# A change to a kernel

A Trainium2 kernel in raw Bass. Each change is traced through the code before it is run; then its result is given, and at the end why.

## The inputs

From the reference program:

~~~python
kernel_name = 'mk_cond_resid_d4_seqx_r8_6dbbe5'
~~~

The reference program's inputs, by name, type and shape:

~~~text
x: float32 [32, 32, 256]
cond_2048: float32 [32, 256]
L0_cond_coupling: float32 [256, 256]
L0_cond_bias: float32 [256]
L1_cond_W_ih: float32 [256, 768]
L1_cond_W_hh: float32 [256, 768]
L1_cond_b_ih: float32 [768]
L1_cond_b_hh: float32 [768]
L3_cond_rms_weight: float32 [256]
L3_cond_Wk: float32 [256, 256]
L3_cond_Wo: float32 [256, 256]
L3_cond_ln_gamma: float32 [256]
L3_cond_ln_beta: float32 [256]
~~~

## The kernel

This version passes the check below. Parts that the changes do not touch are left out, as marked.

~~~python
from contextlib import ExitStack
import numpy as np
import concourse.bass as bass
from concourse import mybir
F32 = mybir.dt.float32
BF16 = mybir.dt.bfloat16
F16 = mybir.dt.float16
I32 = mybir.dt.int32
ALU = mybir.AluOpType
ACT = mybir.ActivationFunctionType
AX_X = mybir.AxisListType.X
P = 128
B, T, N = 32, 32, 256
R = N // P
J = 4
W = R * B
TILES = B // 4
FIRST = 3
HALFWAY = 14
PEEL = 3
NBLK = 8
EPS = 1e-6
DT, EPSN, ALPHA, BETA, CLAMP = 0.01, 0.08, 0.7, 0.8, 20.0
C = 0.5 * DT
SHIFT = ALPHA / BETA
# ... lines 26 to 38 left out
PU = 2 * PNC[4]
K_ID, K_FEAT, K_IND, K_BD, K_HALF, K_END = 0, 128, 130, 162, 178, 182
def constants():
    k = np.zeros((P, K_END), np.float32)
    k[:, K_ID:K_ID + P] = np.eye(P)
    p = np.arange(P)
    for r in range(R):
        k[:, K_FEAT + r] = -(P * r + p)
    k[p, K_IND + (p // T) * NBLK + (p % T) // (T // NBLK)] = 1
    k[p, K_BD + p // NBLK] = 1
    k[:, K_HALF:K_HALF + 4] = -0.5
    bsel = np.zeros((P, P), np.float32)
    for part in range(3):
        for j in range(J):
            for s in range(2):
                bsel[32 * part + 2 * j + s, 32 * j:32 * j + 32] = 1
    return k, bsel
def build(nc, x, cond, coupling, l0_bias, w_ih, w_hh, b_ih, b_hh, rms_w, wk, wo, gamma, beta, konst, kbsel, out):
    with ExitStack() as ctx:
        def sb(name, shape, dt=F32):
            return ctx.enter_context(nc.sbuf_tensor(name, shape, dt))
        def ps(name, shape, dt=F32):
            return ctx.enter_context(nc.psum_tensor(name, shape, dt))
        def sem(name):
            return ctx.enter_context(nc.semaphore(name))
        kon = sb("kon", [P, K_END])
        bselw = sb("bselw", [P, P])
        bselb = sb("bselb", [P, P], BF16)
        coup = sb("coup", [P, R, N])
        cmax = sb("cmax", [P, 3])
        unit = sb("unit", [P, 4])
        w_hi = sb("w_hi", [P, R, R, P], F16)
        w_lo = sb("w_lo", [P, R, R, P], F16)
        condn = sb("condn", [B + 1, N])
        condT = sb("condT", [P, W])
        xfirst = sb("xfirst", [B, FIRST, N])
        xn = sb("xn", [P, TILES, N])
        xT = sb("xT", [P, T, W])
        drv = sb("drv", [P, T, W])
        drv3 = sb("drv3", [P, T, W])
        lb = sb("lb", [P, R])
# ... lines 80 to 99 left out
        lin4 = sb("lin4", [P, 2, W])
        linf = sb("linf", [P, 3, W])
        q1f = sb("q1f", [P, W])
        wih = sb("wih", [P, R, 3, N])
        whh = sb("whh", [P, R, 3, N])
        bsrc = sb("bsrc", [P, 4, 64])
        bres = sb("bres", [8, N])
        bprt = sb("bprt", [8, N], BF16)
        bmov = sb("bmov", [P, N], BF16)
# ... lines 109 to 122 left out
        ixb = sb("ixb", [P, B * N])
        dist = sb("dist", [P, R, N])
        hat = sb("hat", [P, B * R * N])
        wkn = sb("wkn", [P, 2, N])
        won = sb("won", [P, 2, N])
        wkT = sb("wkT", [P, 2, N])
        woT = sb("woT", [P, 2, N])
        rmsb = sb("rmsb", [P, N])
        qvb = sb("qvb", [P, N])
        qk = sb("qk", [P, N])
        gam = sb("gam", [P, N])
        bet = sb("bet", [P, N])
        x3 = xn
        x3b = drv[:, :, :].rearrange("p t w -> p (t w)").rearrange("p (g n) -> p g n", g=TILES)
        blk = sb("blk", [P, 2, N])
        blkT = sb("blkT", [P, 2, 2, P])
# ... lines 139 to 157 left out
        p_l0 = ps("p_l0", [P, 512])
        p_gru = [ps(f"p_gru{i}", [P, 512]) for i in range(2)]
        p_x = ps("p_x", [P, 512])
        p_x3 = ps("p_x3", [P, 4, 2, N])
        scratch = nc.dram_tensor("grid_scratch", [B, N], F32, kind="Internal").ap()
        ident = kon[:, K_ID:K_ID + P]
        coupT = (p_gru[0], p_x)
        ld_coup, ld_cond, ld_kon = sem("ld_coup"), sem("ld_cond"), sem("ld_kon")
        ld_grid, ld_ih, ld_hh, ld_bias, ld_att, ld_kb = sem("ld_grid"), sem("ld_ih"), sem("ld_hh"), sem("ld_bias"), sem("ld_att"), sem("ld_kb")
        ld_x = [sem(f"ld_x{i}") for i in range(2)]
        ld_first, ld_ix = sem("ld_first"), sem("ld_ix")
        zeroed, grid_step, grid_ready, grid_out = sem("zeroed"), sem("grid_step"), sem("grid_ready"), sem("grid_out")
        cmax_ready, cmax_psum, unit_ready, unit_step = (
            sem("cmax_ready"), sem("cmax_psum"), sem("unit_ready"), sem("unit_step"))
        coupT_psum, w_hi_ready, w_hi_act, w_ready, condT_psum, start_ready = (
            sem("coupT_psum"), sem("w_hi_ready"), sem("w_hi_act"), sem("w_ready"), sem("condT_psum"), sem("start_ready"))
        xT_psum, first_psum, first_ready, xT_ready, dbias_ready, drv_ready = (
            sem("xT_psum"), sem("first_psum"), sem("first_ready"), sem("xT_ready"), sem("dbias_ready"), sem("drv_ready"))
        part_ready, rest_ready, bias_ready, bias_act, qk_ready = sem("part_ready"), sem("rest_ready"), sem("bias_ready"), sem("bias_act"), sem("qk_ready")
        q_ready, q_kept, clipped, t_hi_ready, t_ready, t_lo_ready = (
            sem("q_ready"), sem("q_kept"), sem("clipped"), sem("t_hi_ready"), sem("t_ready"), sem("t_lo_ready"))
# ... lines 179 to 185 left out
        rn_ready, pre_ready, un_ready, hB_ready, hT_ready = (
            sem("rn_ready"), sem("pre_ready"), sem("un_ready"), sem("hB_ready"), sem("hT_ready"))
        dist_ready, hat_ready, mix_ready = sem("dist_ready"), sem("hat_ready"), sem("mix_ready")
        wT_psum, wT_ready = sem("wT_psum"), sem("wT_ready")
        x3_psum, x3_act, x3_dve, x3b_ready = sem("x3_psum"), sem("x3_act"), sem("x3_dve"), sem("x3b_ready")
        blk_psum, blk_ready, blkT_psum, blkT_ready = sem("blk_psum"), sem("blk_ready"), sem("blkT_psum"), sem("blkT_ready")
        key_psum, val_psum, val_ready, ss_ready, sc_ready, ms_ready, rs_ready, score_ready = (
# ... lines 193 to 198 left out
        LIN = ["pa", "l3", "pb", "l4a", "lfb", "l4b", "pc", "lfc", "pd"]
        def lin_count(t, name):
            return len(LIN) * t + LIN.index(name) + 1
        q_of = {1: q1, 2: q2, 3: q3, 4: q4h}
        q_psum = p_x[:, 0:W]
        CUBIC = {1: -C / 3, 2: -C / 3, 3: -C / 3, 4: -2 * C / 9}
        SELF = {1: 1.0, 2: 0.0, 3: 0.0, 4: 2 * LFC[4]}
        SOFT = 7
# ... lines 207 to 211 left out
        block = ctx.enter_context(nc.Block())
        @block.sync
        def _(sp):
            sp.dma_start(coup[:, :, :], coupling.rearrange("(r p) n -> p r n", r=R)).then_inc(ld_coup, 16)
            sp.dma_start(condn[0:B, :], cond).then_inc(ld_cond, 16)
            sp.dma_start(condn[B:B + 1, :], l0_bias.rearrange("(o n) -> o n", o=1)).then_inc(ld_cond, 16)
            sp.dma_start(xfirst[:, :, :], x[:, 0:FIRST, :]).then_inc(ld_first, 16)
            rows = x.rearrange("(g b) t n -> (b t) g n", b=4)
            for h in range(2):
                sp.dma_start(xn[:, 4 * h:4 * h + 4, :], rows[:, 4 * h:4 * h + 4, :]).then_inc(ld_x[h], 16)
            sp.wait_ge(zeroed, 1)
            bi = b_ih.rearrange("(g r j i) -> j g r i", g=3, r=R, j=J)
            bh = b_hh.rearrange("(g r j i) -> j (g r) i", g=3, r=R, j=J)
            bd = bsrc[:, :, :].rearrange("p g (r i) -> p g r i", r=R)
            sp.dma_start(bd[0:8:2, 0, :, :], bi[:, 2, :, :]).then_inc(ld_bias, 16)
            sp.dma_start(bd[0:8:2, 1:3, :, :], bi[:, 0:2, :, :]).then_inc(ld_bias, 16)
            sp.dma_start(bd[1:8:2, 1:4, :, :].rearrange("p g r i -> p (g r) i"), bh).then_inc(ld_bias, 16)
            sp.dma_start(bselw[:, :], kbsel).then_inc(ld_kb, 16)
            rows = w_ih.rearrange("(r p) m -> p r m", r=R)
            sp.dma_start(wih[:, :, 0, :], rows[:, :, 2 * N:3 * N]).then_inc(ld_ih, 16)
            sp.dma_start(wih[:, :, 1:3, :].rearrange("p r g n -> p r (g n)"), rows[:, :, 0:2 * N]).then_inc(ld_ih, 16)
            sp.dma_start(whh[:, :, :, :].rearrange("p r g n -> p r (g n)"),
                         w_hh.rearrange("(r p) m -> p r m", r=R)).then_inc(ld_hh, 16)
            sp.wait_ge(grid_ready, 1)
            sp.dma_start(scratch.rearrange("b (q f) -> (b q) f", f=64), gridx[:, :]).then_inc(grid_out, 16)
            sp.wait_ge(grid_out, 16)
            flat = scratch.rearrange("b n -> (b n)")
            for h in range(4):
                seg = B * N // 4
                sp.dma_start(ixb[:, seg * h:seg * (h + 1)],
                             flat[seg * h:seg * (h + 1)].partition_broadcast(P)).then_inc(ld_ix, 16)
            sp.dma_start(wkn[:, :, :], wk.rearrange("(c p) h -> p c h", p=P)).then_inc(ld_att, 16)
            sp.dma_start(won[:, :, :], wo.rearrange("(c p) h -> p c h", p=P)).then_inc(ld_att, 16)
            sp.dma_start(rmsb[:, :], rms_w.partition_broadcast(P)).then_inc(ld_att, 16)
            sp.dma_start(gam[:, :], gamma.partition_broadcast(P)).then_inc(ld_att, 16)
            sp.dma_start(bet[:, :], beta.partition_broadcast(P)).then_inc(ld_att, 16)
            sp.dma_start(qvb[:, :], cond[1, :].partition_broadcast(P)).then_inc(ld_att, 16)
            for g in (0, 1, 4, 5):
                if g < 2:
                    sp.wait_ge(y_pool, g + 1)
                else:
                    sp.wait_ge(y_dve, g + 1)
                sp.dma_start(out[4 * g:4 * g + 4, :, :].rearrange("b t n -> (b t) n"), yout[:, g, :]).then_inc(stored, 16)
            sp.wait_ge(stored, 16 * TILES)
        @block.scalar
        def _(act):
            act.dma_start(kon[:, :], konst).then_inc(ld_kon, 16)
            act.dma_start(gridn[:, :], cond.rearrange("b (q f) -> (b q) f", f=64)).then_inc(ld_grid, 16)
            act.wait_ge(condT_psum, 1)
            cp = p_l0[:, 0:R * (B + 1)].rearrange("p (r b) -> p r b", r=R)
            nc.scalar.copy(condT[:, :].rearrange("p (r b) -> p r b", r=R), cp[:, :, 0:B])
            nc.scalar.copy(lb[:, :].rearrange("p (r o) -> p r o", o=1), cp[:, :, B:B + 1]).then_inc(start_ready, 1)
            def x_bank(k):
                h, r = divmod(k, R)
                act.wait_ge(xT_psum, k + 1)
                nc.scalar.copy(xT[:, FIRST:T, 32 * r + 16 * h:32 * r + 16 * h + 16].rearrange("p t b -> p b t"),
                               p_x3[:, k, :, :].rearrange("p g n -> p (g n)").rearrange(
                                   "p (b t) -> p b t", t=T)[:, :, FIRST:T]).then_inc(xT_ready, 1)
            def scale_p(t, which):
                act.wait_ge(p_ready, t + 1)
                if which == "f":
                    nc.scalar.mul(gpf[:, :], pu[:, :], -PU * LFC[0]).then_inc(spf_ready, 1)
                elif which == 2:
                    nc.scalar.mul(gp[:, 0, :], pu[:, :], PU * C).then_inc(sp2_ready, 1)
                else:
                    nc.scalar.mul(gp[:, 1, :], pu[:, :], -PU * L3C[0]).then_inc(sp3_ready, 1)
                    nc.scalar.mul(gp[:, 2, :], pu[:, :], -PU * L4C[0]).then_inc(sp4_ready, 1)
# ... lines 279 to 281 left out
            def hat_weight(b, r):
                act.wait_ge(dist_ready, b * R + (r + 1))
                nc.scalar.activation(hat[:, bass.ds(b * R * N + r * N, N)], dist[:, r, :], ACT.Relu,
                                     bias=1.0, scale=-1.0).then_inc(hat_ready, 1)
            def bias_part(n):
                if n == 0:
                    act.wait_ge(zeroed, 3)
                    act.wait_ge(ld_bias, 48)
                    nc.scalar.copy(bmov[0:8, :], bsrc[0:8, :, :].rearrange("p g f -> p (g f)")).then_inc(part_ready, 1)
                else:
                    act.wait_ge(rest_ready, 1)
                    nc.scalar.copy(bprt[:, :], bres[:, :]).then_inc(part_ready, 1)
                    nc.scalar.copy(bmov[32:40, :], bres[:, :]).then_inc(bias_act, 1)
# ... lines 295 to 307 left out
            def step(t, network, gates, hats):
                u_parity[0] = t % 2
                for s in range(1, 5):
                    if network:
# ... lines 312 to 316 left out
                        if s == 1:
                            act.wait_ge(clipped, t + 1)
                            src = q1[:, :]
                        nc.scalar.activation(sq[:, :], src, ACT.Square, scale=scale).then_inc(sq_ready, 1)
                    if t == 0:
                        x_bank(s - 1)
                    if s == 1:
                        if gates:
                            gate_rz(t - 2)
# ... lines 326 to 348 left out
                        if network and t != T - 1:
                            scale_p(t + 1, 2)
                            scale_p(t + 1, 34)
            act.wait_ge(first_psum, 1)
            nc.scalar.copy(xT[:, 0:FIRST, :].rearrange("p t w -> p (t w)"), p_x3[:, 3, 0, 0:FIRST * W]).then_inc(first_ready, 1)
            scale_p(0, 2)
            scale_p(0, 34)
            act.wait_ge(coupT_psum, 1)
            act.wait_ge(unit_step, 4)
            nc.scalar.activation(w_hi[:, 1, :, :].rearrange("p b n -> p (b n)"), coupT[1][:, 0:N], ACT.Copy,
                                 scale=unit[:, 1:2]).then_inc(w_hi_act, 1)
            for t in range(PEEL):
                step(t, True, t >= 2, False)
# ... lines 362 to 375 left out
            hat_weight(T - 2, 0)
            hat_weight(T - 2, 1)
            hat_batch(T - 1)
            act.wait_ge(wT_psum, 1)
            nc.scalar.copy(wkT[:, :, :].rearrange("p c n -> p (c n)"), p_x[:, :]).then_inc(wT_ready, 1)
            act.wait_ge(wT_psum, 2)
            nc.scalar.copy(woT[:, :, :].rearrange("p c n -> p (c n)"), p_l0[:, :]).then_inc(wT_ready, 1)
            def sampled(g):
                act.wait_ge(x3_psum, g + 1)
                nc.scalar.copy(x3[:, g, :], p_x3[:, g % 4, g // 4, :]).then_inc(x3_act, 1)
# ... lines 386 to 402 left out
            def block_sums(h):
                act.wait_ge(blk_psum, h + 1)
                nc.scalar.copy(blk[:, h, :], p_x[:, 0:N]).then_inc(blk_ready, 1)
# ... lines 406 to 421 left out
                act.dma_start(out[4 * g:4 * g + 4, :, :].rearrange("b t n -> (b t) n"), yout[:, g, :]).then_inc(stored, 16)
        @block.tensor
        def _(pe):
            pe.wait_ge(ld_coup, 16)
            pe.wait_ge(ld_kon, 16)
            for rm in range(R):
                for rnn in range(R):
                    ins = nc.tensor.transpose(coupT[rm][:, rnn * P:rnn * P + P], coup[:, rnn, P * rm:P * rm + P], ident)
            ins.then_inc(coupT_psum, 1)
            pe.wait_ge(ld_cond, 32)
            for r in range(R):
                ins = nc.tensor.transpose(p_l0[:, (B + 1) * r:(B + 1) * (r + 1)], condn[:, P * r:P * r + P], kon[0:B + 1, K_ID:K_ID + B + 1])
            ins.then_inc(condT_psum, 1)
            pe.wait_ge(cmax_ready, 1)
            nc.tensor.matmul(p_gru[1][:, 0:P], cmax[:, 0:1].broadcast_to([P, P]), ident, start=True, stop=True).then_inc(cmax_psum, 1)
            pe.wait_ge(ld_first, 16)
            for r in range(R):
                for t in range(FIRST):
                    c0 = (R * t + r) * B
                    ins = nc.tensor.transpose(p_x3[:, 3, 0, c0:c0 + B], xfirst[:, t, P * r:P * r + P], kon[0:B, K_ID:K_ID + B])
            ins.then_inc(first_psum, 1)
            def x_bank(k):
                h, r = divmod(k, R)
                pe.wait_ge(ld_x[h], 16)
                if k == 3:
                    pe.wait_ge(first_ready, 1)
                for g in range(4):
                    ins = nc.tensor.transpose(p_x3[:, k, g // 2, P * (g % 2):P * (g % 2) + P],
                                              xn[:, 4 * h + g, P * r:P * r + P], ident)
                ins.then_inc(xT_psum, 1)
            x_bank(0)
            def couple(w, tt, first, last):
                for rnn in range(R):
                    for rm in range(R):
                        ins = nc.tensor.matmul(p_l0[:, 32 * rnn:32 * rnn + 32], w[:, rm, rnn, :], tt[:, 32 * rm:32 * rm + 32],
                                               start=first and rnn == 0 and rm == 0, stop=last and rm == R - 1,
                                               skip_group_check=True)
                return ins
            def gate_bias(par):
                nc.tensor.matmul(p_gru[par][:, 0:N], bselb[:, :], bmov[:, :], start=True, stop=False, skip_group_check=True)
            def gate_x(par, r):
                for j in range(J):
                    nc.tensor.matmul(p_gru[par][32 * j:32 * j + 32, 0:192], x1[:, par, 32 * r:32 * r + 32],
                                     wih[:, r, :, :].rearrange("p g (q i) -> p g q i", q=R)[:, :, :, 32 * j:32 * j + 32], start=False, stop=False, skip_group_check=True)
            def gate_h(par, r):
                for j in range(J):
                    ins = nc.tensor.matmul(p_gru[par][32 * j:32 * j + 32, 64:256], hT[:, 32 * r:32 * r + 32],
                                           whh[:, r, :, :].rearrange("p g (q i) -> p g q i", q=R)[:, :, :, 32 * j:32 * j + 32], start=False, stop=(r == R - 1),
                                           skip_group_check=True)
                if r == R - 1:
                    ins.then_inc(gate_psum, 1)
# ... lines 473 to 475 left out
            def step(t, network, products):
                par = (t - 1) % 2
                for s in range(1, 5):
                    if network:
                        pe.wait_ge(t_hi_ready, t * 4 + s)
                        if s > 1:
                            pe.wait_ge(q_kept, t * 3 + s - 1)
                        if t == 0 and s == 1:
                            pe.wait_ge(w_hi_ready, 1)
                            pe.wait_ge(w_hi_act, 1)
                        couple(w_hi, t_hi, True, False)
                        if t == 0 and s == 1:
                            pe.wait_ge(w_ready, 1)
                        couple(w_lo, t_hi, False, False)
                    if network:
                        pe.wait_ge(t_lo_ready, t * 4 + s)
                        couple(w_hi, t_lo, False, True).then_inc(coupled, 1)
                        if t == 0 and s < 4:
                            x_bank(s)
                    if s == 1 and products:
                        if t == 1:
                            pe.wait_ge(bias_ready, 1)
                            pe.wait_ge(bias_act, 2)
                        gate_bias(par)
                    if products:
                        if s == 1:
                            if t == 1:
                                pe.wait_ge(ld_ih, 16 * 2)
                            pe.wait_ge(x1_ready, t)
                            gate_x(par, 0)
                        if s == 2:
                            gate_x(par, 1)
                        if s == 3:
                            if t == 1:
                                pe.wait_ge(ld_hh, 16)
                            pe.wait_ge(hT_ready, t)
                            gate_h(par, 0)
                        if s == 4:
                            gate_h(par, 1)
            for t in range(T):
                step(t, True, t >= 1)
            step(T, False, True)
            pe.wait_ge(ld_att, 16 * 6)
            pe.wait_ge(q_ready, 4 * T + 1)
            for n, (src, dst) in enumerate(((wkn, p_x), (won, p_l0))):
                for ch in range(2):
                    for ck in range(2):
                        c0 = ch * N + ck * P
                        ins = nc.tensor.transpose(dst[:, c0:c0 + P], src[:, ck, P * ch:P * ch + P], ident)
                ins.then_inc(wT_psum, 1)
            def sample(g):
                pe.wait_ge(mix_ready, 4 * g + 4)
                if g >= 4:
# ... lines 529 to 534 left out
                                               start=(r == 0 and g < 4), stop=(r == R - 1), skip_group_check=True)
                ins.then_inc(x3_psum, 1)
            def block_sums(h):
                pe.wait_ge(wT_ready, 2)
                if h == 1:
                    pe.wait_ge(blk_ready, 1)
                for g in range(4 * h, 4 * h + 4):
# ... lines 542 to 595 left out
            attend(1)
        @block.gpsimd
        def _(pool):
            nc.gpsimd.memset(bsrc[:, :, :], 0.0).then_inc(zeroed, 1)
            nc.gpsimd.memset(bmov[:, :], 0.0).then_inc(zeroed, 1)
            nc.gpsimd.memset(score[:, :, :], 0.0).then_inc(zeroed, 1)
            pool.wait_ge(ld_grid, 16)
            nc.gpsimd.tensor_scalar(gridn[:, :], gridn[:, :], 1.0, 0.5 * (N - 1), ALU.add, ALU.mult).then_inc(grid_step, 1)
            pool.wait_ge(grid_step, 1)
            nc.gpsimd.tensor_scalar(gridx[:, :], gridn[:, :], 0.0, float(N - 1), ALU.max, ALU.min).then_inc(grid_ready, 1)
            pool.wait_ge(start_ready, 1)
            nc.gpsimd.tensor_scalar(pu[:, :], condT[:, :], -SHIFT, 1.0 / PU, ALU.add, ALU.mult).then_inc(p_ready, 1)
            for n, c in enumerate((C, C / 3)):
                ins = nc.gpsimd.tensor_scalar(dbias[:, n, :], lb[:, :], -SHIFT, c, ALU.add, ALU.mult)
            ins.then_inc(dbias_ready, 1)
            pool.wait_ge(dbias_ready, 1)
            pool.wait_ge(first_ready, 1)
            driven = [0]
            def drive(first, last, third):
                c, dst = ((C, drv), (C / 3, drv3))[third]
                for r in range(R):
                    ins = nc.gpsimd.tensor_scalar(dst[:, first:last, 32 * r:32 * r + 32], xT[:, first:last, 32 * r:32 * r + 32],
                                                  c, dbias[:, third, r:r + 1], ALU.mult, ALU.add)
                ins.then_inc(drv_ready, 1)
                driven[0] += 1
                pool.wait_ge(drv_ready, driven[0])
            def bias_rest(source, part, out_ap, signal):
                pool.wait_ge(part_ready, part)
                nc.gpsimd.tensor_tensor(out_ap, source, (bmov[0:8, :], bprt[:, :])[part - 1], ALU.subtract).then_inc(signal, 1)
# ... lines 625 to 627 left out
            def step(t, network, inputs, gates, hats):
                if network:
                    pool.wait_ge(sp3_ready, t + 1)
                    nc.gpsimd.tensor_tensor(z[:, 1, :], drv[:, t, :], gp[:, 1, :], ALU.subtract).then_inc(z3_ready, 1)
                pool.wait_ge(clipped, t + 1)
                if inputs:
                    if not network:
                        pool.wait_ge(x2_ready, t - 2)
                    nc.gpsimd.tensor_tensor(x1[:, (t - 1) % 2, :], xT[:, t - 1, :], q1[:, :], ALU.add).then_inc(x1_ready, 1)
                if network:
                    pool.wait_ge(sp4_ready, t + 1)
                    nc.gpsimd.tensor_tensor(z[:, 2, :], drv[:, t, :], gp[:, 2, :], ALU.subtract).then_inc(z4_ready, 1)
                    nc.gpsimd.tensor_scalar(q1f[:, :], q1[:, :], LFC[1], 0.0, ALU.mult, ALU.add).then_inc(q1f_ready, 1)
                    if t == 0:
                        drive(0, FIRST, 1)
                    pool.wait_ge(spf_ready, t + 1)
                    nc.gpsimd.tensor_tensor(zf[:, :], drv3[:, t, :], gpf[:, :], ALU.subtract).then_inc(zf_ready, 1)
                    pool.wait_ge(q1f_ready, t + 1)
                    pool.wait_ge(zf_ready, t + 1)
                    nc.gpsimd.tensor_tensor(linf[:, 0, :], zf[:, :], q1f[:, :], ALU.add).then_inc(lfa_ready, 1)
                if t == 0:
                    bias_rest(bsrc[0:8, :, :].rearrange("p g f -> p (g f)"), 1, bres[:, :], rest_ready)
                    pool.wait_ge(rest_ready, 1)
                    bias_rest(bres[:, :], 2, bmov[64:72, :], bias_ready)
                    pool.wait_ge(bias_ready, 1)
                if gates:
                    keep(t)
                if t == 1:
                    pool.wait_ge(xT_ready, 2 * R)
                    drive(FIRST, T, 0)
                elif t in (2, 3):
                    drive((FIRST, HALFWAY)[t - 2], (HALFWAY, T)[t - 2], 1)
                if hats:
                    add_identity(nc.gpsimd, pool, t - PEEL - 1)
                if gates:
                    mix(t)
                if network:
                    pool.wait_ge(lin_done, lin_count(t, "pd"))
                    nc.gpsimd.tensor_scalar(pu[:, :], pn[:, 1, :], (-CLAMP - SHIFT) / PU, (CLAMP - SHIFT) / PU,
                                            ALU.max, ALU.min).then_inc(p_ready, 1)
                    if t != T - 1:
                        z2(t + 1)
# ... lines 670 to 706 left out
            def plus_shifted(m):
                for g in (2 * m, 2 * m + 1):
                    pool.wait_ge(gam_pool, g + 1)
                    nc.gpsimd.tensor_tensor(yout[:, g, :], nrm[:, g, :], x3b[:, g, :], ALU.add).then_inc(y_pool, 1)
# ... lines 711 to 724 left out
        def _(dve):
            dve.wait_ge(ld_coup, 16)
            nc.vector.tensor_reduce(cmax[:, 0:1], coup[:, :, :].rearrange("p r n -> p (r n)"), AX_X, ALU.max,
                                    apply_absolute_value=True).then_inc(cmax_ready, 1)
            dve.wait_ge(start_ready, 1)
            nc.vector.tensor_copy(q1raw[:, :], condT[:, :]).then_inc(q_ready, 1)
            nc.vector.tensor_copy(q1[:, :], condT[:, :]).then_inc(clipped, 1)
            nc.vector.tensor_copy(hT[:, :], condT[:, :]).then_inc(hT_ready, 1)
# ... lines 733 to 741 left out
            nc.vector.reciprocal(unit[:, 1:2], unit[:, 0:1]).then_inc(unit_step, 1)
            nc.vector.tensor_scalar(unit[:, 2:3], unit[:, 0:1], C, None, ALU.mult)
            nc.vector.tensor_scalar(unit[:, 3:4], unit[:, 0:1], C / 3, None, ALU.mult).then_inc(unit_ready, 1)
            dve.wait_ge(coupT_psum, 1)
            dve.wait_ge(unit_step, 4)
            for rm in range(R):
                hi = w_hi[:, rm, :, :].rearrange("p b n -> p (b n)")
                if rm == 0:
                    nc.vector.tensor_scalar(hi, coupT[0][:, 0:N], unit[:, 1:2], None, ALU.mult).then_inc(w_hi_ready, 1)
                    dve.wait_ge(w_hi_ready, 1)
                else:
                    dve.wait_ge(w_hi_act, 1)
                ins = nc.vector.scalar_tensor_tensor(out=w_lo[:, rm, :, :].rearrange("p b n -> p (b n)"), in0=coupT[rm][:, 0:N],
                                                     scalar=unit[:, 1:2], in1=hi, op0=ALU.mult, op1=ALU.subtract)
            ins.then_inc(w_ready, 1)
            dve.wait_ge(unit_ready, 1)
# ... lines 758 to 862 left out
            def sampled(g):
                dve.wait_ge(x3_psum, g + 1)
                nc.vector.tensor_copy(x3[:, g, :], p_x3[:, g % 4, g // 4, :]).then_inc(x3_dve, 1)
# ... lines 866 to 869 left out
                nc.vector.tensor_tensor_reduce(out=junk[:, h, 1, :], in0=p_gru[h][:, 0:N], in1=qk[:, :], scale=1.0, scalar=0.0,
                                               op0=ALU.mult, op1=ALU.add, accum_out=sc[:, h:h + 1]).then_inc(sc_ready, 1)
            def scores_end(h):
                dve.wait_ge(zeroed, 3)
                dve.wait_ge(sc_ready, h + 1)
                dve.wait_ge(rs_ready, h + 1)
                nc.vector.tensor_tensor(score[:, h, 0:1], sc[:, h:h + 1], rs[:, h:h + 1], ALU.mult).then_inc(score_ready, 1)
# ... lines 877 to 923 left out
            def finish(g):
                dve.wait_ge(rstd_ready, g // 2 + 1)
                dve.wait_ge(x3b_ready, g + 1)
                dve.wait_ge(nrm_dve, g // 4 * 2 + g % 2 + 1)
                nc.vector.scalar_tensor_tensor(out=yout[:, g, :], in0=nrm[:, g, :], scalar=rstd[:, g:g + 1],
                                               in1=x3b[:, g, :], op0=ALU.mult, op1=ALU.add).then_inc(y_dve, 1)
# ... lines 930 to 966 left out
            finish(6)
            finish(7)
            plus_shifted(2)
_INS = ["x", "cond_2048", "L0_cond_coupling", "L0_cond_bias", "L1_cond_W_ih", "L1_cond_W_hh", "L1_cond_b_ih",
        "L1_cond_b_hh", "L3_cond_rms_weight", "L3_cond_Wk", "L3_cond_Wo", "L3_cond_ln_gamma", "L3_cond_ln_beta"]
def kernel(**inputs):
    import concourse.bacc as _bacc
    from concourse.bass_utils import run_bass_kernel_spmd as _run
    nc = _bacc.Bacc("TRN2", target_bir_lowering=False, num_devices=1)
    arrays, args = {}, []
    named = [(n, np.ascontiguousarray(inputs[n])) for n in _INS]
    named += list(zip(("const_tables", "const_bias_rows"), constants()))
    for name, a in named:
        arrays[f"in_{name}_dram"] = a
        args.append(nc.dram_tensor(f"in_{name}_dram", a.shape, mybir.dt.from_np(a.dtype), kind="ExternalInput").ap())
    res = nc.dram_tensor("out_0_dram", (B, T, N), F32, kind="ExternalOutput").ap()
    build(nc, *args, res)
    r = _run(nc, [arrays], core_ids=[0])
    return r.results[0]["out_0_dram"]
~~~

## The check

Each version is built for the chip and then run in the instruction-level simulator with its race detector on. The run must end, and the outputs must be finite and agree with the reference within bounds. A version can fail by a data race, a semaphore race, a deadlock, NaN or inf, wrong values, a read of memory that it has not written, or a refusal by the build. The simulator fills memory that was never written with NaN and refuses most reads of bytes that still belong to an earlier tile.

## Change 1, to the kernel above

~~~diff
--- before.py
+++ after.py
@@ -53,7 +53,7 @@
             for s in range(2):
                 bsel[32 * part + 2 * j + s, 32 * j:32 * j + 32] = 1
     return k, bsel
-def build(nc, x, cond, coupling, l0_bias, w_ih, w_hh, b_ih, b_hh, rms_w, wk, wo, gamma, beta, konst, kbsel, out):
+def build(nc, x, cond, cond_t, coup_t, l0_bias, w_ih, w_hh, gate_b, rms_w, wk_t, wo_t, gamma, beta, konst, kbsel, out):
     with ExitStack() as ctx:
         def sb(name, shape, dt=F32):
             return ctx.enter_context(nc.sbuf_tensor(name, shape, dt))
@@ -69,10 +69,8 @@
         unit = sb("unit", [P, 4])
         w_hi = sb("w_hi", [P, R, R, P], F16)
         w_lo = sb("w_lo", [P, R, R, P], F16)
-        condn = sb("condn", [B + 1, N])
         condT = sb("condT", [P, W])
-        xfirst = sb("xfirst", [B, FIRST, N])
-        xn = sb("xn", [P, TILES, N])
+        x3 = sb("x3", [P, TILES, N])
         xT = sb("xT", [P, T, W])
         drv = sb("drv", [P, T, W])
         drv3 = sb("drv3", [P, T, W])
@@ -100,9 +98,9 @@
         lin4 = sb("lin4", [P, 2, W])
         linf = sb("linf", [P, 3, W])
         q1f = sb("q1f", [P, W])
-        wih = sb("wih", [P, R, 3, N])
-        whh = sb("whh", [P, R, 3, N])
-        bsrc = sb("bsrc", [P, 4, 64])
+        wih = sb("wih", [P, R, J, 192])
+        whh = sb("whh", [P, R, J, 192])
+        bsrc = sb("bsrc", [8, N])
         bres = sb("bres", [8, N])
         bprt = sb("bprt", [8, N], BF16)
         bmov = sb("bmov", [P, N], BF16)
@@ -123,8 +121,6 @@
         ixb = sb("ixb", [P, B * N])
         dist = sb("dist", [P, R, N])
         hat = sb("hat", [P, B * R * N])
-        wkn = sb("wkn", [P, 2, N])
-        won = sb("won", [P, 2, N])
         wkT = sb("wkT", [P, 2, N])
         woT = sb("woT", [P, 2, N])
         rmsb = sb("rmsb", [P, N])
@@ -132,7 +128,6 @@
         qk = sb("qk", [P, N])
         gam = sb("gam", [P, N])
         bet = sb("bet", [P, N])
-        x3 = xn
         x3b = drv[:, :, :].rearrange("p t w -> p (t w)").rearrange("p (g n) -> p g n", g=TILES)
         blk = sb("blk", [P, 2, N])
         blkT = sb("blkT", [P, 2, 2, P])
@@ -161,18 +156,14 @@
         p_x3 = ps("p_x3", [P, 4, 2, N])
         scratch = nc.dram_tensor("grid_scratch", [B, N], F32, kind="Internal").ap()
         ident = kon[:, K_ID:K_ID + P]
-        coupT = (p_gru[0], p_x)
         ld_coup, ld_cond, ld_kon = sem("ld_coup"), sem("ld_cond"), sem("ld_kon")
         ld_grid, ld_ih, ld_hh, ld_bias, ld_att, ld_kb = sem("ld_grid"), sem("ld_ih"), sem("ld_hh"), sem("ld_bias"), sem("ld_att"), sem("ld_kb")
-        ld_x = [sem(f"ld_x{i}") for i in range(2)]
-        ld_first, ld_ix = sem("ld_first"), sem("ld_ix")
+        ld_first, ld_x, ld_ix = sem("ld_first"), sem("ld_x"), sem("ld_ix")
         zeroed, grid_step, grid_ready, grid_out = sem("zeroed"), sem("grid_step"), sem("grid_ready"), sem("grid_out")
         cmax_ready, cmax_psum, unit_ready, unit_step = (
             sem("cmax_ready"), sem("cmax_psum"), sem("unit_ready"), sem("unit_step"))
-        coupT_psum, w_hi_ready, w_hi_act, w_ready, condT_psum, start_ready = (
-            sem("coupT_psum"), sem("w_hi_ready"), sem("w_hi_act"), sem("w_ready"), sem("condT_psum"), sem("start_ready"))
-        xT_psum, first_psum, first_ready, xT_ready, dbias_ready, drv_ready = (
-            sem("xT_psum"), sem("first_psum"), sem("first_ready"), sem("xT_ready"), sem("dbias_ready"), sem("drv_ready"))
+        w_hi_ready, w_hi_act, w_ready = sem("w_hi_ready"), sem("w_hi_act"), sem("w_ready")
+        dbias_ready, drv_ready = sem("dbias_ready"), sem("drv_ready")
         part_ready, rest_ready, bias_ready, bias_act, qk_ready = sem("part_ready"), sem("rest_ready"), sem("bias_ready"), sem("bias_act"), sem("qk_ready")
         q_ready, q_kept, clipped, t_hi_ready, t_ready, t_lo_ready = (
             sem("q_ready"), sem("q_kept"), sem("clipped"), sem("t_hi_ready"), sem("t_ready"), sem("t_lo_ready"))
@@ -186,7 +177,6 @@
         rn_ready, pre_ready, un_ready, hB_ready, hT_ready = (
             sem("rn_ready"), sem("pre_ready"), sem("un_ready"), sem("hB_ready"), sem("hT_ready"))
         dist_ready, hat_ready, mix_ready = sem("dist_ready"), sem("hat_ready"), sem("mix_ready")
-        wT_psum, wT_ready = sem("wT_psum"), sem("wT_ready")
         x3_psum, x3_act, x3_dve, x3b_ready = sem("x3_psum"), sem("x3_act"), sem("x3_dve"), sem("x3b_ready")
         blk_psum, blk_ready, blkT_psum, blkT_ready = sem("blk_psum"), sem("blk_ready"), sem("blkT_psum"), sem("blkT_ready")
         key_psum, val_psum, val_ready, ss_ready, sc_ready, ms_ready, rs_ready, score_ready = (
@@ -212,26 +202,14 @@
         block = ctx.enter_context(nc.Block())
         @block.sync
         def _(sp):
-            sp.dma_start(coup[:, :, :], coupling.rearrange("(r p) n -> p r n", r=R)).then_inc(ld_coup, 16)
-            sp.dma_start(condn[0:B, :], cond).then_inc(ld_cond, 16)
-            sp.dma_start(condn[B:B + 1, :], l0_bias.rearrange("(o n) -> o n", o=1)).then_inc(ld_cond, 16)
-            sp.dma_start(xfirst[:, :, :], x[:, 0:FIRST, :]).then_inc(ld_first, 16)
-            rows = x.rearrange("(g b) t n -> (b t) g n", b=4)
-            for h in range(2):
-                sp.dma_start(xn[:, 4 * h:4 * h + 4, :], rows[:, 4 * h:4 * h + 4, :]).then_inc(ld_x[h], 16)
-            sp.wait_ge(zeroed, 1)
-            bi = b_ih.rearrange("(g r j i) -> j g r i", g=3, r=R, j=J)
-            bh = b_hh.rearrange("(g r j i) -> j (g r) i", g=3, r=R, j=J)
-            bd = bsrc[:, :, :].rearrange("p g (r i) -> p g r i", r=R)
-            sp.dma_start(bd[0:8:2, 0, :, :], bi[:, 2, :, :]).then_inc(ld_bias, 16)
-            sp.dma_start(bd[0:8:2, 1:3, :, :], bi[:, 0:2, :, :]).then_inc(ld_bias, 16)
-            sp.dma_start(bd[1:8:2, 1:4, :, :].rearrange("p g r i -> p (g r) i"), bh).then_inc(ld_bias, 16)
+            sp.dma_start(coup[:, :, :], coup_t).then_inc(ld_coup, 16)
+            sp.dma_start(lb[:, :], l0_bias).then_inc(ld_cond, 16)
+            sp.dma_start(xT[:, 0:FIRST, :], x[:, 0:FIRST, :]).then_inc(ld_first, 16)
+            sp.dma_start(xT[:, FIRST:T, :], x[:, FIRST:T, :]).then_inc(ld_x, 16)
+            sp.dma_start(bsrc[:, :], gate_b).then_inc(ld_bias, 16)
             sp.dma_start(bselw[:, :], kbsel).then_inc(ld_kb, 16)
-            rows = w_ih.rearrange("(r p) m -> p r m", r=R)
-            sp.dma_start(wih[:, :, 0, :], rows[:, :, 2 * N:3 * N]).then_inc(ld_ih, 16)
-            sp.dma_start(wih[:, :, 1:3, :].rearrange("p r g n -> p r (g n)"), rows[:, :, 0:2 * N]).then_inc(ld_ih, 16)
-            sp.dma_start(whh[:, :, :, :].rearrange("p r g n -> p r (g n)"),
-                         w_hh.rearrange("(r p) m -> p r m", r=R)).then_inc(ld_hh, 16)
+            sp.dma_start(wih[:, :, :, :], w_ih).then_inc(ld_ih, 16)
+            sp.dma_start(whh[:, :, :, :], w_hh).then_inc(ld_hh, 16)
             sp.wait_ge(grid_ready, 1)
             sp.dma_start(scratch.rearrange("b (q f) -> (b q) f", f=64), gridx[:, :]).then_inc(grid_out, 16)
             sp.wait_ge(grid_out, 16)
@@ -240,8 +218,8 @@
                 seg = B * N // 4
                 sp.dma_start(ixb[:, seg * h:seg * (h + 1)],
                              flat[seg * h:seg * (h + 1)].partition_broadcast(P)).then_inc(ld_ix, 16)
-            sp.dma_start(wkn[:, :, :], wk.rearrange("(c p) h -> p c h", p=P)).then_inc(ld_att, 16)
-            sp.dma_start(won[:, :, :], wo.rearrange("(c p) h -> p c h", p=P)).then_inc(ld_att, 16)
+            sp.dma_start(wkT[:, :, :], wk_t).then_inc(ld_att, 16)
+            sp.dma_start(woT[:, :, :], wo_t).then_inc(ld_att, 16)
             sp.dma_start(rmsb[:, :], rms_w.partition_broadcast(P)).then_inc(ld_att, 16)
             sp.dma_start(gam[:, :], gamma.partition_broadcast(P)).then_inc(ld_att, 16)
             sp.dma_start(bet[:, :], beta.partition_broadcast(P)).then_inc(ld_att, 16)
@@ -255,18 +233,9 @@
             sp.wait_ge(stored, 16 * TILES)
         @block.scalar
         def _(act):
+            act.dma_start(condT[:, :], cond_t).then_inc(ld_cond, 16)
             act.dma_start(kon[:, :], konst).then_inc(ld_kon, 16)
             act.dma_start(gridn[:, :], cond.rearrange("b (q f) -> (b q) f", f=64)).then_inc(ld_grid, 16)
-            act.wait_ge(condT_psum, 1)
-            cp = p_l0[:, 0:R * (B + 1)].rearrange("p (r b) -> p r b", r=R)
-            nc.scalar.copy(condT[:, :].rearrange("p (r b) -> p r b", r=R), cp[:, :, 0:B])
-            nc.scalar.copy(lb[:, :].rearrange("p (r o) -> p r o", o=1), cp[:, :, B:B + 1]).then_inc(start_ready, 1)
-            def x_bank(k):
-                h, r = divmod(k, R)
-                act.wait_ge(xT_psum, k + 1)
-                nc.scalar.copy(xT[:, FIRST:T, 32 * r + 16 * h:32 * r + 16 * h + 16].rearrange("p t b -> p b t"),
-                               p_x3[:, k, :, :].rearrange("p g n -> p (g n)").rearrange(
-                                   "p (b t) -> p b t", t=T)[:, :, FIRST:T]).then_inc(xT_ready, 1)
             def scale_p(t, which):
                 act.wait_ge(p_ready, t + 1)
                 if which == "f":
@@ -285,9 +254,9 @@
                                      bias=1.0, scale=-1.0).then_inc(hat_ready, 1)
             def bias_part(n):
                 if n == 0:
-                    act.wait_ge(zeroed, 3)
-                    act.wait_ge(ld_bias, 48)
-                    nc.scalar.copy(bmov[0:8, :], bsrc[0:8, :, :].rearrange("p g f -> p (g f)")).then_inc(part_ready, 1)
+                    act.wait_ge(zeroed, 2)
+                    act.wait_ge(ld_bias, 16)
+                    nc.scalar.copy(bmov[0:8, :], bsrc[:, :]).then_inc(part_ready, 1)
                 else:
                     act.wait_ge(rest_ready, 1)
                     nc.scalar.copy(bprt[:, :], bres[:, :]).then_inc(part_ready, 1)
@@ -318,8 +287,6 @@
                             act.wait_ge(clipped, t + 1)
                             src = q1[:, :]
                         nc.scalar.activation(sq[:, :], src, ACT.Square, scale=scale).then_inc(sq_ready, 1)
-                    if t == 0:
-                        x_bank(s - 1)
                     if s == 1:
                         if gates:
                             gate_rz(t - 2)
@@ -349,13 +316,10 @@
                         if network and t != T - 1:
                             scale_p(t + 1, 2)
                             scale_p(t + 1, 34)
-            act.wait_ge(first_psum, 1)
-            nc.scalar.copy(xT[:, 0:FIRST, :].rearrange("p t w -> p (t w)"), p_x3[:, 3, 0, 0:FIRST * W]).then_inc(first_ready, 1)
             scale_p(0, 2)
             scale_p(0, 34)
-            act.wait_ge(coupT_psum, 1)
             act.wait_ge(unit_step, 4)
-            nc.scalar.activation(w_hi[:, 1, :, :].rearrange("p b n -> p (b n)"), coupT[1][:, 0:N], ACT.Copy,
+            nc.scalar.activation(w_hi[:, 1, :, :].rearrange("p b n -> p (b n)"), coup[:, 1, :], ACT.Copy,
                                  scale=unit[:, 1:2]).then_inc(w_hi_act, 1)
             for t in range(PEEL):
                 step(t, True, t >= 2, False)
@@ -376,10 +340,6 @@
             hat_weight(T - 2, 0)
             hat_weight(T - 2, 1)
             hat_batch(T - 1)
-            act.wait_ge(wT_psum, 1)
-            nc.scalar.copy(wkT[:, :, :].rearrange("p c n -> p (c n)"), p_x[:, :]).then_inc(wT_ready, 1)
-            act.wait_ge(wT_psum, 2)
-            nc.scalar.copy(woT[:, :, :].rearrange("p c n -> p (c n)"), p_l0[:, :]).then_inc(wT_ready, 1)
             def sampled(g):
                 act.wait_ge(x3_psum, g + 1)
                 nc.scalar.copy(x3[:, g, :], p_x3[:, g % 4, g // 4, :]).then_inc(x3_act, 1)
@@ -422,34 +382,9 @@
                 act.dma_start(out[4 * g:4 * g + 4, :, :].rearrange("b t n -> (b t) n"), yout[:, g, :]).then_inc(stored, 16)
         @block.tensor
         def _(pe):
-            pe.wait_ge(ld_coup, 16)
             pe.wait_ge(ld_kon, 16)
-            for rm in range(R):
-                for rnn in range(R):
-                    ins = nc.tensor.transpose(coupT[rm][:, rnn * P:rnn * P + P], coup[:, rnn, P * rm:P * rm + P], ident)
-            ins.then_inc(coupT_psum, 1)
-            pe.wait_ge(ld_cond, 32)
-            for r in range(R):
-                ins = nc.tensor.transpose(p_l0[:, (B + 1) * r:(B + 1) * (r + 1)], condn[:, P * r:P * r + P], kon[0:B + 1, K_ID:K_ID + B + 1])
-            ins.then_inc(condT_psum, 1)
             pe.wait_ge(cmax_ready, 1)
             nc.tensor.matmul(p_gru[1][:, 0:P], cmax[:, 0:1].broadcast_to([P, P]), ident, start=True, stop=True).then_inc(cmax_psum, 1)
-            pe.wait_ge(ld_first, 16)
-            for r in range(R):
-                for t in range(FIRST):
-                    c0 = (R * t + r) * B
-                    ins = nc.tensor.transpose(p_x3[:, 3, 0, c0:c0 + B], xfirst[:, t, P * r:P * r + P], kon[0:B, K_ID:K_ID + B])
-            ins.then_inc(first_psum, 1)
-            def x_bank(k):
-                h, r = divmod(k, R)
-                pe.wait_ge(ld_x[h], 16)
-                if k == 3:
-                    pe.wait_ge(first_ready, 1)
-                for g in range(4):
-                    ins = nc.tensor.transpose(p_x3[:, k, g // 2, P * (g % 2):P * (g % 2) + P],
-                                              xn[:, 4 * h + g, P * r:P * r + P], ident)
-                ins.then_inc(xT_psum, 1)
-            x_bank(0)
             def couple(w, tt, first, last):
                 for rnn in range(R):
                     for rm in range(R):
@@ -462,11 +397,11 @@
             def gate_x(par, r):
                 for j in range(J):
                     nc.tensor.matmul(p_gru[par][32 * j:32 * j + 32, 0:192], x1[:, par, 32 * r:32 * r + 32],
-                                     wih[:, r, :, :].rearrange("p g (q i) -> p g q i", q=R)[:, :, :, 32 * j:32 * j + 32], start=False, stop=False, skip_group_check=True)
+                                     wih[:, r, j, :], start=False, stop=False, skip_group_check=True)
             def gate_h(par, r):
                 for j in range(J):
                     ins = nc.tensor.matmul(p_gru[par][32 * j:32 * j + 32, 64:256], hT[:, 32 * r:32 * r + 32],
-                                           whh[:, r, :, :].rearrange("p g (q i) -> p g q i", q=R)[:, :, :, 32 * j:32 * j + 32], start=False, stop=(r == R - 1),
+                                           whh[:, r, j, :], start=False, stop=(r == R - 1),
                                            skip_group_check=True)
                 if r == R - 1:
                     ins.then_inc(gate_psum, 1)
@@ -490,8 +425,6 @@
                     if network:
                         pe.wait_ge(t_lo_ready, t * 4 + s)
                         couple(w_hi, t_lo, False, True).then_inc(coupled, 1)
-                        if t == 0 and s < 4:
-                            x_bank(s)
                     if s == 1 and products:
                         if t == 1:
                             pe.wait_ge(bias_ready, 1)
@@ -500,7 +433,7 @@
                     if products:
                         if s == 1:
                             if t == 1:
-                                pe.wait_ge(ld_ih, 16 * 2)
+                                pe.wait_ge(ld_ih, 16)
                             pe.wait_ge(x1_ready, t)
                             gate_x(par, 0)
                         if s == 2:
@@ -517,12 +450,6 @@
             step(T, False, True)
             pe.wait_ge(ld_att, 16 * 6)
             pe.wait_ge(q_ready, 4 * T + 1)
-            for n, (src, dst) in enumerate(((wkn, p_x), (won, p_l0))):
-                for ch in range(2):
-                    for ck in range(2):
-                        c0 = ch * N + ck * P
-                        ins = nc.tensor.transpose(dst[:, c0:c0 + P], src[:, ck, P * ch:P * ch + P], ident)
-                ins.then_inc(wT_psum, 1)
             def sample(g):
                 pe.wait_ge(mix_ready, 4 * g + 4)
                 if g >= 4:
@@ -535,7 +462,6 @@
                                                start=(r == 0 and g < 4), stop=(r == R - 1), skip_group_check=True)
                 ins.then_inc(x3_psum, 1)
             def block_sums(h):
-                pe.wait_ge(wT_ready, 2)
                 if h == 1:
                     pe.wait_ge(blk_ready, 1)
                 for g in range(4 * h, 4 * h + 4):
@@ -596,20 +522,19 @@
             attend(1)
         @block.gpsimd
         def _(pool):
-            nc.gpsimd.memset(bsrc[:, :, :], 0.0).then_inc(zeroed, 1)
             nc.gpsimd.memset(bmov[:, :], 0.0).then_inc(zeroed, 1)
             nc.gpsimd.memset(score[:, :, :], 0.0).then_inc(zeroed, 1)
             pool.wait_ge(ld_grid, 16)
             nc.gpsimd.tensor_scalar(gridn[:, :], gridn[:, :], 1.0, 0.5 * (N - 1), ALU.add, ALU.mult).then_inc(grid_step, 1)
             pool.wait_ge(grid_step, 1)
             nc.gpsimd.tensor_scalar(gridx[:, :], gridn[:, :], 0.0, float(N - 1), ALU.max, ALU.min).then_inc(grid_ready, 1)
-            pool.wait_ge(start_ready, 1)
+            pool.wait_ge(ld_cond, 32)
             nc.gpsimd.tensor_scalar(pu[:, :], condT[:, :], -SHIFT, 1.0 / PU, ALU.add, ALU.mult).then_inc(p_ready, 1)
             for n, c in enumerate((C, C / 3)):
                 ins = nc.gpsimd.tensor_scalar(dbias[:, n, :], lb[:, :], -SHIFT, c, ALU.add, ALU.mult)
             ins.then_inc(dbias_ready, 1)
             pool.wait_ge(dbias_ready, 1)
-            pool.wait_ge(first_ready, 1)
+            pool.wait_ge(ld_first, 16)
             driven = [0]
             def drive(first, last, third):
                 c, dst = ((C, drv), (C / 3, drv3))[third]
@@ -646,14 +571,14 @@
                     pool.wait_ge(zf_ready, t + 1)
                     nc.gpsimd.tensor_tensor(linf[:, 0, :], zf[:, :], q1f[:, :], ALU.add).then_inc(lfa_ready, 1)
                 if t == 0:
-                    bias_rest(bsrc[0:8, :, :].rearrange("p g f -> p (g f)"), 1, bres[:, :], rest_ready)
+                    bias_rest(bsrc[:, :], 1, bres[:, :], rest_ready)
                     pool.wait_ge(rest_ready, 1)
                     bias_rest(bres[:, :], 2, bmov[64:72, :], bias_ready)
                     pool.wait_ge(bias_ready, 1)
                 if gates:
                     keep(t)
                 if t == 1:
-                    pool.wait_ge(xT_ready, 2 * R)
+                    pool.wait_ge(ld_x, 16)
                     drive(FIRST, T, 0)
                 elif t in (2, 3):
                     drive((FIRST, HALFWAY)[t - 2], (HALFWAY, T)[t - 2], 1)
@@ -726,7 +651,7 @@
             dve.wait_ge(ld_coup, 16)
             nc.vector.tensor_reduce(cmax[:, 0:1], coup[:, :, :].rearrange("p r n -> p (r n)"), AX_X, ALU.max,
                                     apply_absolute_value=True).then_inc(cmax_ready, 1)
-            dve.wait_ge(start_ready, 1)
+            dve.wait_ge(ld_cond, 32)
             nc.vector.tensor_copy(q1raw[:, :], condT[:, :]).then_inc(q_ready, 1)
             nc.vector.tensor_copy(q1[:, :], condT[:, :]).then_inc(clipped, 1)
             nc.vector.tensor_copy(hT[:, :], condT[:, :]).then_inc(hT_ready, 1)
@@ -742,16 +667,15 @@
             nc.vector.reciprocal(unit[:, 1:2], unit[:, 0:1]).then_inc(unit_step, 1)
             nc.vector.tensor_scalar(unit[:, 2:3], unit[:, 0:1], C, None, ALU.mult)
             nc.vector.tensor_scalar(unit[:, 3:4], unit[:, 0:1], C / 3, None, ALU.mult).then_inc(unit_ready, 1)
-            dve.wait_ge(coupT_psum, 1)
             dve.wait_ge(unit_step, 4)
             for rm in range(R):
                 hi = w_hi[:, rm, :, :].rearrange("p b n -> p (b n)")
                 if rm == 0:
-                    nc.vector.tensor_scalar(hi, coupT[0][:, 0:N], unit[:, 1:2], None, ALU.mult).then_inc(w_hi_ready, 1)
+                    nc.vector.tensor_scalar(hi, coup[:, 0, :], unit[:, 1:2], None, ALU.mult).then_inc(w_hi_ready, 1)
                     dve.wait_ge(w_hi_ready, 1)
                 else:
                     dve.wait_ge(w_hi_act, 1)
-                ins = nc.vector.scalar_tensor_tensor(out=w_lo[:, rm, :, :].rearrange("p b n -> p (b n)"), in0=coupT[rm][:, 0:N],
+                ins = nc.vector.scalar_tensor_tensor(out=w_lo[:, rm, :, :].rearrange("p b n -> p (b n)"), in0=coup[:, rm, :],
                                                      scalar=unit[:, 1:2], in1=hi, op0=ALU.mult, op1=ALU.subtract)
             ins.then_inc(w_ready, 1)
             dve.wait_ge(unit_ready, 1)
@@ -870,7 +794,7 @@
                 nc.vector.tensor_tensor_reduce(out=junk[:, h, 1, :], in0=p_gru[h][:, 0:N], in1=qk[:, :], scale=1.0, scalar=0.0,
                                                op0=ALU.mult, op1=ALU.add, accum_out=sc[:, h:h + 1]).then_inc(sc_ready, 1)
             def scores_end(h):
-                dve.wait_ge(zeroed, 3)
+                dve.wait_ge(zeroed, 2)
                 dve.wait_ge(sc_ready, h + 1)
                 dve.wait_ge(rs_ready, h + 1)
                 nc.vector.tensor_tensor(score[:, h, 0:1], sc[:, h:h + 1], rs[:, h:h + 1], ALU.mult).then_inc(score_ready, 1)
@@ -967,17 +891,45 @@
             finish(6)
             finish(7)
             plus_shifted(2)
-_INS = ["x", "cond_2048", "L0_cond_coupling", "L0_cond_bias", "L1_cond_W_ih", "L1_cond_W_hh", "L1_cond_b_ih",
-        "L1_cond_b_hh", "L3_cond_rms_weight", "L3_cond_Wk", "L3_cond_Wo", "L3_cond_ln_gamma", "L3_cond_ln_beta"]
+def rows_on_partitions(w):
+    return w.reshape(R, P, -1).transpose(1, 0, 2)
+def gate_weights(w, gates):
+    blocks = w.reshape(R, P, 3, R, J, 32)[:, :, gates]
+    return blocks.transpose(1, 0, 4, 2, 3, 5).reshape(P, R, J, 192)
+def gate_biases(b_ih, b_hh):
+    bi = b_ih.reshape(3, R, J, 32).transpose(2, 0, 1, 3)
+    bh = b_hh.reshape(3, R, J, 32).transpose(2, 0, 1, 3)
+    rows = np.zeros((J, 2, 4, R, 32), np.float32)
+    rows[:, 0, 0] = bi[:, 2]
+    rows[:, 0, 1:3] = bi[:, 0:2]
+    rows[:, 1, 1:4] = bh
+    return rows.reshape(8, N)
+def laid_out(i):
+    konst, bsel = constants()
+    return [
+        ("x", i["x"].reshape(B, T, R, P).transpose(3, 1, 2, 0).reshape(P, T, W)),
+        ("cond", i["cond_2048"]),
+        ("cond_t", i["cond_2048"].reshape(B, R, P).transpose(2, 1, 0).reshape(P, W)),
+        ("coup_t", rows_on_partitions(i["L0_cond_coupling"].T)),
+        ("l0_bias", i["L0_cond_bias"].reshape(R, P).T),
+        ("w_ih", gate_weights(i["L1_cond_W_ih"], [2, 0, 1])),
+        ("w_hh", gate_weights(i["L1_cond_W_hh"], [0, 1, 2])),
+        ("gate_b", gate_biases(i["L1_cond_b_ih"], i["L1_cond_b_hh"])),
+        ("rms_w", i["L3_cond_rms_weight"]),
+        ("wk_t", rows_on_partitions(i["L3_cond_Wk"].T)),
+        ("wo_t", rows_on_partitions(i["L3_cond_Wo"].T)),
+        ("gamma", i["L3_cond_ln_gamma"]),
+        ("beta", i["L3_cond_ln_beta"]),
+        ("const_tables", konst),
+        ("const_bias_rows", bsel),
+    ]
 def kernel(**inputs):
     import concourse.bacc as _bacc
     from concourse.bass_utils import run_bass_kernel_spmd as _run
     nc = _bacc.Bacc("TRN2", target_bir_lowering=False, num_devices=1)
     arrays, args = {}, []
-    named = [(n, np.ascontiguousarray(inputs[n])) for n in _INS]
-    named += list(zip(("const_tables", "const_bias_rows"), constants()))
-    for name, a in named:
-        arrays[f"in_{name}_dram"] = a
+    for name, a in laid_out({n: np.asarray(a) for n, a in inputs.items()}):
+        arrays[f"in_{name}_dram"] = a = np.ascontiguousarray(a)
         args.append(nc.dram_tensor(f"in_{name}_dram", a.shape, mybir.dt.from_np(a.dtype), kind="ExternalInput").ap())
     res = nc.dram_tensor("out_0_dram", (B, T, N), F32, kind="ExternalOutput").ap()
     build(nc, *args, res)
~~~

### Trace

1. The hunks in order.
 - The `build` signature takes `cond_t`, `coup_t`, `gate_b`, `wk_t`, `wo_t`.
 - `condn`, `xfirst`, `xn`, `wkn`, `won` go. `x3` becomes its own [P,8,256] buffer. `wih`/`whh` become [P,R,J,192] and `bsrc` becomes [8,N].
 - `coupT` (p_gru[0], p_x) goes, as do `coupT_psum`, `condT_psum`, `start_ready`, `xT_psum`, `first_psum`, `first_ready`, `xT_ready`, `wT_psum`, `wT_ready`. `ld_x` becomes one semaphore.
 - sync: direct loads of `coup`, `lb`, `xT` in two pieces, `bsrc`, `wih`, `whh`, `wkT`, `woT`; its `zeroed` wait goes.
 - scalar: loads `condT`; the PSUM copies go; `bias_part` waits on 2 and 16; `w_hi[:,1]` reads `coup`.
 - tensor: all layout transposes go; `gate_x`/`gate_h` use new slices; `ld_ih` is 16; `block_sums` loses `wT_ready`.
 - gpsimd: one memset fewer; waits move to `ld_cond`, `ld_first`, `ld_x`.
 - vector: waits on `ld_cond`; reads `coup` for `w_hi`/`w_lo`; `zeroed` is 2.
 - host: layout functions and a new argument list.

2. Does the argument list line up? `laid_out` yields x, cond, cond_t, coup_t, l0_bias, w_ih, w_hh, gate_b, rms_w, wk_t, wo_t, gamma, beta, const_tables, const_bias_rows. `build` takes the same fifteen in that order, then `out`. `ascontiguousarray` precedes each shape read. Matches.

3. Is `coup` the old `coupT`? Old: `coupT[rm][q, 128*rnn+i]` = coupling[128*rnn+i, 128*rm+q]. New: `rows_on_partitions(coupling.T)` at [q, rm, n] is coupling[n, 128*rm+q]. With n = 128*rnn+i these are equal. `cmax` now holds per-column maxima rather than per-row ones. The PE matmul with `ident` spreads all 128 to every partition; the fold that follows sits in left-out lines, and a maximum over all 128 is the same global number either way.

4. Are `xT`, `condT` and `lb` laid out right? x.reshape(B,T,R,P).transpose(3,1,2,0) gives [p,t,32r+b]. The old copy put 32r+16h+b' from `xn` groups 4h+g, batch 4(4h+g)+b_local = 16h+b', so the index is the same. For t=0, r=1, b=5 both give column 37. `condT` by transpose(2,1,0) gives [p,32r+b]; `lb` by reshape(R,P).T gives [p,r]. Equal to the old copies.

5. Gate weights: column index is 256g+128q+32j+i, which `reshape(R,P,3,R,J,32)` splits exactly. The transpose (1,0,4,2,3,5) gives [p,r,j,g,q,i], 3*2*32 = 192. The old moving operand, sliced at 32j, walked g, q, i. `w_ih` gates [2,0,1] match the old slot 0 = 2N:3N with slots 1:3 = 0:2N; `w_hh` keeps natural order. Outputs 0:192 and 64:256 each take 192 columns, within the 512-column bank limit.

6. Biases: `rows[:,0,0]=bi[:,2]`, `rows[:,0,1:3]=bi[:,0:2]`, `rows[:,1,1:4]=bh` reshape to row 2j+s, column 64g+32r+i. The old strided DMAs wrote partitions 0:8:2 and 1:8:2 with that column order, and zeros elsewhere came from the memset; `np.zeros` now supplies them. The array covers all of `bsrc`, so no byte read is unwritten.

7. Can any changed semaphore miss its count, or be met early?
 - `ld_cond`: `lb` from sync 16 and `condT` from scalar 16, total 32; both waits ask 32. The Trainium skill warns that partial counts on a shared DMA semaphore say nothing; a wait for the whole total escapes that.
 - `ld_bias` 16 of 16, `ld_ih` 16 of 16, `ld_first` 16 of 16, `ld_x` 16 of 16.
 - `ld_att`: wkT, woT, rmsb, gam, bet, qvb = 96, and the wait is 16*6.
 - `zeroed`: two memsets, both printed waits ask 2.
 Closed for the printed lines.

8. Who orders the new direct readers? Scalar reads `coup[:,1,:]` after `unit_step` 4. Vector makes `unit_step` after waiting `ld_coup` 16 itself, so the load is before both. The count of 4 includes unprinted increments, and its wait is unaltered. Pool reads `bsrc` in `bias_rest` after `part_ready` 1, which scalar signals after `ld_bias` 16. `bmov[0:8]` is written by scalar after `zeroed` 2, past the `bmov` memset.

9. Is `xT` read before its load lands? Pool waits `ld_first` before `drive` and `x1`; `drive(0,FIRST,1)` at t=0 touches rows 0..2. At t=1 it waits `ld_x` 16 before `drive(FIRST,T,0)`. `x1` reads `xT[:,t-1]`: row 0 at t=1, row 3 at t=4, row 31 at t=32, all after their loads.

10. What ordering left with the scalar waits on PE? Scalar once followed `ld_kon` through `condT_psum`. Now the chain is PE `ld_kon`, `cmax` matmul, `cmax_psum`, vector's `unit` work, `unit_step` 4, before scalar's steps. The vector wait on `cmax_psum` is in left-out lines. `scale_p(0,...)` reads only `pu`, behind `p_ready`. Pool's early printed work reads `condT`, `lb` and grid data, not `kon`.

11. PSUM after removal: does `block_sums` overwrite `p_x` too early without `wT_ready`? `p_x[:,0:W]` is the q bank. PE still waits `q_ready` 4T+1 = 129; that last q needs `coupled` for t=31, s=4, which waits `t_lo_ready`, behind the step's inputs. The left-out q lines are not printed, but `block_sums` also consumes sampled `x3`, produced by scalar and vector after their own step code in program order. The removed transposes and copies that used `p_x` and `p_l0` were what `wT_ready` guarded, and they are gone together.

12. Does any accumulation rely on a removed transpose's bits? `couple` starts with `start=True` at rnn=0, rm=0, clearing p_l0's bank; rnn=1 then overwrites. `gate_bias` starts p_gru. `sample` with g<4 starts each of the four p_x3 banks, and g>=4 lands in the other half, whose bits that start cleared. Every group opens its own bank.

13. `wkT`: old [q,ch,128ck+i] = wk[128ck+i,128ch+q]; new Wk.T rows give the same, likewise `woT`. Their first printed-order use on PE is behind `ld_att` 96. Space shrinks. Operands: vector `scalar_tensor_tensor` now has two SBUF inputs, both starting at partition 0, so the skill's quadrant hazard does not apply; fp32 input and F16 output stay as they were.

14. Weighing: every layout formula reproduces the old index map, each count equals its supply, and each removed wait left with the traffic it protected. The riskiest new access is scalar reading `coup[:,1,:]` with no wait on `ld_coup`; `act.wait_ge(unit_step, 4)` behind vector's `dve.wait_ge(ld_coup, 16)` closes it. Left-out users of removed names remain the residual risk. A pass is forecast.

Verdict before the run: it passes the check (chance of passing: 88 in 100).

### Result

The version passed the check. It also gave the right result on a Trainium2 chip.

## Why change 1 passed

A near version failed with a semaphore race:

~~~text
SemaphoreRace: Pool (I-4003) waits for semaphore $109 ld_x >= 16, which can be met by SP (I-54) (incremented it to 16) and also by SP (I-55) (incremented it to 32): on hardware the wait may pass after either.
~~~

From that version to this one:

~~~diff
--- before.py
+++ after.py
@@ -159,5 +159,5 @@
         ld_coup, ld_cond, ld_kon = sem("ld_coup"), sem("ld_cond"), sem("ld_kon")
         ld_grid, ld_ih, ld_hh, ld_bias, ld_att, ld_kb = sem("ld_grid"), sem("ld_ih"), sem("ld_hh"), sem("ld_bias"), sem("ld_att"), sem("ld_kb")
-        ld_x, ld_ix = sem("ld_x"), sem("ld_ix")
+        ld_first, ld_x, ld_ix = sem("ld_first"), sem("ld_x"), sem("ld_ix")
         zeroed, grid_step, grid_ready, grid_out = sem("zeroed"), sem("grid_step"), sem("grid_ready"), sem("grid_out")
         cmax_ready, cmax_psum, unit_ready, unit_step = (
@@ -205,5 +205,5 @@
             sp.dma_start(coup[:, :, :], coup_t).then_inc(ld_coup, 16)
             sp.dma_start(lb[:, :], l0_bias).then_inc(ld_cond, 16)
-            sp.dma_start(xT[:, 0:FIRST, :], x[:, 0:FIRST, :]).then_inc(ld_x, 16)
+            sp.dma_start(xT[:, 0:FIRST, :], x[:, 0:FIRST, :]).then_inc(ld_first, 16)
             sp.dma_start(xT[:, FIRST:T, :], x[:, FIRST:T, :]).then_inc(ld_x, 16)
             sp.dma_start(bsrc[:, :], gate_b).then_inc(ld_bias, 16)
@@ -535,5 +535,5 @@
             ins.then_inc(dbias_ready, 1)
             pool.wait_ge(dbias_ready, 1)
-            pool.wait_ge(ld_x, 16)
+            pool.wait_ge(ld_first, 16)
             driven = [0]
             def drive(first, last, third):
@@ -579,5 +579,5 @@
                     keep(t)
                 if t == 1:
-                    pool.wait_ge(ld_x, 32)
+                    pool.wait_ge(ld_x, 16)
                     drive(FIRST, T, 0)
                 elif t in (2, 3):
~~~

The easiest place to break is the load of `xT`, now two DMAs from the sync queue. Pool needs rows 0 to 2 early and the rest only at t=1. `sp.dma_start(xT[:, 0:FIRST, :], x[:, 0:FIRST, :]).then_inc(ld_first, 16)` gives the first piece its own semaphore, so `pool.wait_ge(ld_first, 16)` can be met by that load alone. The second piece alone raises `ld_x`, awaited with 16 before `drive(FIRST, T, 0)`.

In the near version both loads raised `ld_x`, and Pool waited for 16, later 32. The message says the wait for 16 (I-4003) can be met by SP I-54 or SP I-55. These are the two `xT` loads, the only lines of the sync block that raise `ld_x`. The deciding rule is in the message: a wait must not be one that either increment can meet. The Trainium skill on DMA gives the ground: each load's engines finish independently, so two loads in flight on one semaphore can reach 16 before the first has landed. Pool could then read rows 0 to 2 of `xT` unlanded; that harm on a chip was not run. Waiting for the full total is safe, which is why `ld_cond`, raised by two loads, holds with both printed waits at 32.

The trace in hindsight. The forecast was right. Steps 7 and 9 decided it: `ld_first` 16 of 16 and `ld_x` 16 of 16, each wait ahead of its reads of `xT`. Step 14 named the `coup` read as riskiest; the near version's failure lay at `xT`. Step 12 is false in "Every group opens its own bank": `start=(r == 0 and g < 4)` lets only groups 0 to 3 of the eight open one, and groups 4 to 7 share those four banks. Step 3 is loose in "per-column maxima rather than per-row ones": each of the 128 values of `cmax` is over two columns, p and 128+p, as each old one was over two rows; the maximum over all 128 is the same. Step 3's fold, step 10's wait on `cmax_psum` and step 11's path from the last q to `coupled` rested on left-out lines. The pass, in simulator and on a chip, settles the doubt over left-out users of removed names.

To carry over. When a change splits a load into DMAs that are awaited at different times, check that each early wait has a semaphore only its own load raises, or that the later loads on its semaphore are ordered after that wait or after the load it counts; with neither, a shared semaphore serves only a wait for the full total.
